# A change to a kernel

A Trainium2 kernel in raw Bass. Each change is traced through the code before it is run; then its result is given, and at the end why.

## The inputs

The reference program's inputs, by name, type and shape:

~~~text
L0_attn_hidden_states: float32 [4, 1024, 128]
L0_attn_w_q: float32 [1024, 128]
L0_attn_w_k: float32 [256, 128]
L0_attn_w_v: float32 [256, 128]
L0_attn_w_o: float32 [128, 1024]
L0_attn_w_kgen: float32 [3, 128]
L0_attn_b_kgen: float32 [3]
L0_attn_w_conv: float32 [128, 1, 3]
L0_attn_b_conv: float32 [128]
L0_ffn_Wr: float32 [128, 8]
L0_ffn_br: float32 [8]
L0_ffn_W1: float32 [8, 128, 512]
L0_ffn_b1: float32 [8, 512]
L0_ffn_W2: float32 [8, 512, 128]
L0_ffn_b2: float32 [8, 128]
L1_attn_Wqkv: float32 [1536, 128]
L1_attn_Wo: float32 [128, 512]
L1_ffn_router_w: float32 [128, 16]
L1_ffn_router_b: float32 [16]
L1_ffn_w1: float32 [16, 128, 256]
L1_ffn_b1: float32 [16, 256]
L1_ffn_w2: float32 [16, 256, 128]
L1_ffn_b2: float32 [16, 128]
~~~

## The kernel

This version passes the check below. Parts that the changes do not touch are left out, as marked.

~~~python
from contextlib import ExitStack
import numpy as np
import concourse.bass as bass
from concourse import mybir
F32, BF16, F16, U32 = (mybir.dt.float32, mybir.dt.bfloat16, mybir.dt.float16, mybir.dt.uint32)
ALU = mybir.AluOpType
ACT = mybir.ActivationFunctionType
AX = mybir.AxisListType.X
P = 128
BANK = 512
START = 1
PLACES = 2
EPS = 1e-5
def gated_layers(nc, x_in, w_q, w_k, w_v, w_o, w_kgen, b_kgen, w_conv, b_conv,
                 wr0, br0, w1_0, b1_0, w2_0, b2_0, w_qkv, w_o1, wr1, br1, w1_1, b1_1, w2_1, b2_1,
                 pos_t, out):
    B, S, C = x_in.shape
    D = 64
    NH = w_q.shape[0] // D
    NKV = w_k.shape[0] // D
    REP = NH // NKV
    T = S // P
    NT = B * T
    HALF = T // 2
    NCH = S // D
    OC = 2 * (D + 1)
    NS = 18
    E0, F0 = wr0.shape[1], w1_0.shape[2]
# ... lines 29 to 38 left out
    WCOLS = n
    ctx = ExitStack()
    with ctx:
        def sb(name, shape, dt=F32):
            return ctx.enter_context(nc.sbuf_tensor(name, shape, dt))
        def sem(name):
            return ctx.enter_context(nc.semaphore(name))
        ps = ctx.enter_context(nc.psum_tensor("ps", [P, 8, BANK], F32))
        x_sb = sb("x_sb", [P, NT, C])
        xnt = sb("xnt", [P, B, S + 2])
        big1 = sb("big1", [P, 2, 8, BANK])
        big2 = sb("big2", [P, T, NH * D])
        wt = sb("wt", [P, WCOLS])
# ... lines 52 to 55 left out
        kst2 = sb("kst2", [P, NKV, S], F16)
        vbd = sb("vbd", [P, NKV, T, OC])
# ... lines 58 to 61 left out
        spare = big3[:].rearrange("p a b -> p (a b)")
        weighted_sb = [spare[:, i * S:(i + 1) * S].rearrange("p (a b) -> p a b", b=D) for i in range(2)]
        ident = sb("ident", [P, P])
        ident_h = sb("ident_h", [P, P], BF16)
        row_chunk = sb("row_chunk", [P, 16])
        negm = [sb(f"negm_{i}", [P, HALF, 32]) for i in range(2)]
        chunk_rows = sb("chunk_rows", [P, 32])
        row_chunks = sb("row_chunks", [P, 4, P])
        zinv = sb("zinv", [P, P])
# ... lines 71 to 76 stand in the diff
        sig = sb("sig", [3, B])
        third = sb("third", [3, P])
        gate = sb("gate", [P, B])
        conv_w = sb("conv_w", [P, 3])
        conv_b = sb("conv_b", [P, 1])
        conv_wg = sb("conv_wg", [P, B, 4])
        wr0_sb = sb("wr0_sb", [P, E0])
        br0_sb = sb("br0_sb", [1, E0])
        route = sb("route", [1, B, E0])
# ... lines 86 to 92 stand in the diff
        mask_kq = sb("mask_kq", [P, P], BF16)
        wr1_sb = sb("wr1_sb", [P, E1])
        br1_sb = sb("br1_sb", [P, E1])
        b1_sb = sb("b1_sb", [P, F1 // P, E1])
        b2_sb = sb("b2_sb", [E1, C])
        share = spare[:, 2 * S:2 * S + BANK].rearrange("p (t e) -> p t e", e=E1)
        carry = spare[:, 2 * S + BANK:3 * S].rearrange("p (t e) -> p t e", e=E1)
        acc = spare[:, 3 * S:3 * S + BANK].rearrange("p (t c) -> p t c", c=C)
        top8 = spare[:, 3 * S + BANK:3 * S + BANK + NT * 8].rearrange("p (t e) -> p t e", e=8)
        def named(*names):
# ... lines 103 to 109 stand in the diff
        dve_step, centered, squared, var_ready, std_ready, normed, xt_psum, xt_copied = named(
            "dve_step", "centered", "squared", "var_ready", "std_ready", "normed", "xt_psum", "xt_copied")
# ... lines 112 to 118 stand in the diff
        s_psum, s_max, mt_psum, mt_ready = named("s_psum", "s_max", "mt_psum", "mt_ready")
        st_psum, e_ready, sum_step, sum_ready, z_psum, zinv_ready, zb_psum, p_ready = named(
# ... lines 121 to 138 left out
        flat1 = big1[:].rearrange("p a b c -> p (a b c)")
        flat2 = big2[:].rearrange("p a b -> p (a b)")
# ... lines 141 to 169 left out
        v1 = [w.rearrange("p (t f) -> p t f", t=T) for w in (vbd[:].rearrange("p k t c -> p (k t c)")[:, 0:T * BANK], spare)]
        unused = wt[:, 0:2 * S].bitcast(F16)
        qhis = [qhi[0][:], qhi[1][:], unused[:, 0:S], unused[:, S:2 * S]]
        q2s = [q2[0][:], q2[1][:], unused[:, 2 * S:3 * S], unused[:, 3 * S:4 * S]]
# ... lines 174 to 192 stand in the diff
        sums = [w[:].rearrange("p f c -> p (f c)")[:, 0:BANK] for w in att_t]
        SLOTS = B * NH * 2
        U = S // P
        MROWS = slice(D, D + 32)
# ... lines 197 to 199 left out
        W1B = S // BANK
        def wide(ap, n):
            shape = list(ap.shape) + [n]
            return ap.unsqueeze(len(ap.shape)).to_broadcast(shape)
# ... lines 204 to 206 left out
        def weights_of(h):
            return (big1[:, 0], big1[:, 1], big3[:], fourth_region)[h % 4]
        def q_place(h):
            return h % 4 // 2, slice(h % 2 * BANK, (h % 2 + 1) * BANK)
# ... lines 211 to 216 stand in the diff
            what, g, i = SHARED[h % (2 * NH)]
            b = h // (2 * NH) + (1 if h % (2 * NH) > NH else 0)
# ... lines 219 to 223 left out
        def chain(signal, ins, eng, tally):
            tally[0] += 1
            ins.then_inc(signal, 1)
            eng.wait_ge(signal, tally[0])
        def place_of(s):
            half, blk = (0, s) if s < HALF else (1, s - HALF)
            return half, blk, max(0, blk - half * HALF) * P
        def sum_count(k, s, m):
            return k * 22 + 2 * (s if s < HALF else s - 1) + m + 1
# ... lines 233 to 248 stand in the diff
            sp.dma_start(conv_w[:], w_conv.rearrange("c a k -> c (a k)")).then_inc(small_loaded, 16)
# ... lines 250 to 270 stand in the diff
            sp.wait_ge(xt_psum, 2 * B * W1B)
            sp.dma_start(up_w, w1_1.rearrange("e c f -> c e f")).then_inc(experts_loaded, 16)
            for f in range(F1 // P):
                sp.dma_start(down_w[:, :, f, :], w2_1[:, f * P:(f + 1) * P, :].rearrange("e p c -> p e c")).then_inc(experts_loaded, 16)
            for b in range(B):
                sp.wait_ge(x1_ready, (b + 1) * 2)
                sp.dma_start(out[b].rearrange("(t p) c -> p t c", p=P),
                             x_sb[:, b * T:(b + 1) * T, :]).then_inc(stored, 16)
            sp.wait_ge(stored, 16 * B)
        @block.gpsimd
        def _(pool):
            step = [0]
            chain(pool_step, nc.gpsimd.memset(ident[:], 0.0), pool, step)
            nc.gpsimd.affine_select(out=ident[:], in_=ident[:], compare_op=ALU.not_equal, fill=1.0, base=0,
# ... lines 285 to 292 stand in the diff
            chain(pool_step, nc.gpsimd.memset(mask_qk[:], 0.0), pool, step)
            chain(pool_step, nc.gpsimd.memset(mask_kq[:], 0.0), pool, step)
            nc.gpsimd.affine_select(out=mask_qk[:], in_=mask_qk[:], compare_op=ALU.is_ge, fill=MASKED, base=0,
# ... lines 296 to 302 stand in the diff
                last = nc.gpsimd.tensor_copy(wk_dup[:, kv, D:P], wk)
            last.then_inc(wk_ready, 1)
            def permute(b):
                pool.wait_ge(conv_ready, b + 1)
                if b:
                    pool.wait_ge(v_psum, b * NKV)
                nc.gpsimd.tensor_copy(hperm.rearrange("p (u c r) -> p c u r", u=U, c=NCH),
                                      hcurs[b % 2][:].rearrange("p (c u r) -> p c u r", u=U, c=NCH)).then_inc(perm_ready, 1)
# ... lines 311 to 362 left out
            for k in range(PAIRS):
# ... lines 364 to 383 left out
                sum_step1(k, 11, 0)
# ... lines 385 to 430 stand in the diff
                    act.wait_ge(q_ready, 2 * k)
# ... lines 432 to 434 left out
            def q_leading(h):
                i, cols = q_place(h)
                act.wait_ge(q_copied, h // 2 + 1)
                if h >= 4:
                    act.wait_ge(q_ready, h - 3)
                    act.wait_ge(st_psum, (h - 3) * U)
# ... lines 441 to 456 left out
            def copy_shared(h):
# ... lines 458 to 467 left out
                else:
                    act.wait_ge(v_psum, b * NKV + g + 1)
                    if b:
                        act.wait_ge(pv_psum, ((b - 1) * NH + NH // 2 + 2 * g + 2) * U)
                    nc.scalar.copy(V[:, g].rearrange("p u d -> p (u d)"), ps[:, 7, :]).then_inc(v_ready, 1)
            def output(k):
                act.wait_ge(pv_psum, (k + 1) * U)
                if k >= 2:
                    act.wait_ge(y_psum, k - 1)
                nc.scalar.mul(outs[:, k % 2], ps[:, 4, :], 1.0 / (NCH + 1e-9)).then_inc(o_ready, 1)
            for h in range(-11, SLOTS + 4):
                here = 0 <= h < SLOTS
                if 0 <= h + 1 < SLOTS:
# ... lines 481 to 486 stand in the diff
                    exps(h, 2)
# ... lines 488 to 494 left out
                if here:
                    exps(h, 6)
# ... lines 497 to 503 stand in the diff
            act.wait_ge(shifted, 1)
            nc.scalar.activation(rt[1], rt[0], ACT.Exp).then_inc(r_exp, 1)
            act.wait_ge(experts_loaded, 16 * 3)
            nc.scalar.copy(up_hi, up_w).then_inc(w_hi_ready, 1)
            nc.scalar.copy(down_hi, down_w).then_inc(w_hi_ready, 1)
# ... lines 509 to 515 left out
            with act.Fori(0, NT // 4) as k:
                for e in range(E1):
                    n = k * E1 + e
                    for f in range(F1 // P):
# ... lines 520 to 522 left out
                        nc.scalar.activation(mid1[:, e % 2, f, :], ps[:, 2 * (e % 2) + f, :], ACT.Gelu,
                                             bias=b1_sb[:, f, e:e + 1]).then_inc(up_ready, 1)
# ... lines 525 to 611 left out
        def _(dve):
            step = [0]
            dve.nop().then_inc(mid_lo_ready, PLACES)
# ... lines 615 to 676 stand in the diff
                    if b >= 2:
                        dve.wait_ge(perm_ready, b - 1)
                        dve.wait_ge(q_psum, (b - 1) * NH)
                    nc.vector.tensor_scalar(hc[:], xnt[:, b, 1:S + 1], wg(1), wg(3), ALU.mult,
                                            ALU.add).then_inc(conv_step, 1)
# ... lines 682 to 701 left out
            def invert(h):
# ... lines 703 to 705 left out
                nc.vector.reciprocal(zinv[:], z_ps).then_inc(zinv_ready, 1)
            def normalize(h, i):
                e = weights_of(h)[:, 2 * i:2 * i + 2, :]
                dve.wait_ge(zb_psum, h + 1)
                nc.vector.tensor_tensor(e, e, ps[:, 5, :].unsqueeze(1).to_broadcast([P, 2, BANK]),
                                        ALU.mult).then_inc(p_ready, 1)
# ... lines 712 to 726 stand in the diff
                    normalize(h - 2, 2)
                    normalize(h - 2, 3)
                if more:
                    maxima(h + 2, 1)
                if late:
                    invert(h - 1)
                if more:
                    maxima(h + 2, 2)
                if late:
                    normalize(h - 1, 0)
                if more:
                    maxima(h + 2, 3)
                if late:
                    normalize(h - 1, 1)
                if shared_of(h) is not None:
                    keys_rest(h)
                if h % 2 and pair_left(h) is not None and pair_left(h) % (NH // 2) == NH // 2 - 1:
                    add_gated(pair_left(h) // (NH // 2))
# ... lines 745 to 751 stand in the diff
                                        ALU.subtract).then_inc(x_lo_ready, 1)
# ... lines 753 to 759 left out
            nc.vector.tensor_tensor(rt[0], rt[0], wide(row, E1), ALU.subtract).then_inc(shifted, 1)
# ... lines 761 to 904 left out
                    add_gated1(k // 4, 0)
# ... lines 906 to 970 stand in the diff
                        pe.wait_ge(q_copied, pair_asked(s) + 1)
                        break
                for s in (h - 1, h - 2, h - 3, h - 4):
                    if shared_of(s) is not None:
                        what, b, g, i = shared_of(s)
                        if what == "key":
                            pe.wait_ge(k_ready, (b * NKV + g) * W1B + i + 1)
                        else:
                            pe.wait_ge(v_ready, b * NKV + g + 1)
# ... lines 980 to 1027 left out
            def turned_scores(h, u):
# ... lines 1029 to 1035 left out
                dst = ps[:, 2 + u % 2, :]
# ... lines 1037 to 1072 left out
            def project_output(k):
# ... lines 1074 to 1077 left out
                for t in range(HALF):
                    last = nc.tensor.matmul(ps[:, 6, t * C:(t + 1) * C], outs[:, k % 2, t * P:(t + 1) * P],
# ... lines 1080 to 1092 stand in the diff
                if 0 <= h + 1 < SLOTS:
# ... lines 1094 to 1099 stand in the diff
                if late:
# ... lines 1101 to 1106 stand in the diff
                if late:
# ... lines 1108 to 1114 left out
                    project_shared(h)
                if h % 2 and pair_left(h) is not None:
# ... lines 1117 to 1129 stand in the diff
            for n in range(NT):
# ... lines 1131 to 1153 left out
            def up(k, e, wait=True):
                for f in range(F1 // P):
                    if wait:
                        pe.wait_ge(up_ready, (k * E1 + e) * 2 + f - 3)
                    dst = ps[:, 2 * (e % 2) + f, :]
# ... lines 1159 to 1163 left out
            def down(k, e):
# ... lines 1165 to 1167 left out
                for t in range(4):
                    dst = ps[:, 4 + e % 2, t * C:(t + 1) * C]
# ... lines 1170 to 1410 left out
~~~

## The check

Each version is built for the chip and then run in the instruction-level simulator with its race detector on. The run must end, and the outputs must be finite and agree with the reference within bounds. A version can fail by a data race, a semaphore race, a deadlock, NaN or inf, wrong values, a read of memory that it has not written, or a refusal by the build. The simulator fills memory that was never written with NaN and refuses most reads of bytes that still belong to an earlier tile.

## Change 1, to the kernel above

~~~diff
--- before.py
+++ after.py
@@ -71,6 +71,7 @@
         att_t = [sb(f"att_t{i}", [P, 8, P]) for i in range(2)]
         prod = [sb(f"prod{i}", [P, C]) for i in range(2)]
         stat = sb("stat", [P, 4, NT])
+        sums_x = sb("sums_x", [P, B])
         ctx_mean = sb("ctx_mean", [P, B])
         kgen_t = sb("kgen_t", [P, 3])
         bkgen = sb("bkgen", [3, 1])
@@ -86,7 +87,7 @@
         route_max = sb("route_max", [1, B, 8])
         route_idx = sb("route_idx", [1, B, 8], U32)
         b1e = sb("b1e", [P, B, F0 // P])
-        ones_row = sb("ones_row", [1, P])
+        b2e = sb("b2e", [P, B])
         vcur = sb("vcur", [P, T, OC])
         pos2 = vcur[:].rearrange("p t c -> p (t c)")[:, 0:S]
         mask_qk = sb("mask_qk", [P, P], BF16)
@@ -103,7 +104,7 @@
             return [sem(name) for name in names]
         x_loaded = [sem(f"x_loaded{b}") for b in range(B)]
         expert_loaded = [sem(f"expert_loaded{b}") for b in range(B)]
-        weights_loaded, small_loaded, stored = named("weights_loaded", "small_loaded", "stored")
+        qkv_loaded, weights_loaded, small_loaded, stored = named("qkv_loaded", "weights_loaded", "small_loaded", "stored")
         ident_ready, pool_step, consts_ready, spread_ready, zeros_ready, chunks_ready = named(
             "ident_ready", "pool_step", "consts_ready", "spread_ready", "zeros_ready", "chunks_ready")
         w_psum, w_copied = named("w_psum", "w_copied")
@@ -112,7 +113,8 @@
         ctx_ready, dyn_psum, sig_ready, gate_psum, route_psum, route_ready = named(
             "ctx_ready", "dyn_psum", "sig_ready", "gate_psum", "route_psum", "route_ready")
         conv_ready, conv_step = named("conv_ready", "conv_step")
-        f1_psum, f1_ready, f2_psum, g_ready = named("f1_psum", "f1_ready", "f2_psum", "g_ready")
+        f1_psum, f1_ready, f2_psum, gt_ready, gx_psum, g_ready, gates_ready = named(
+            "f1_psum", "f1_ready", "f2_psum", "gt_ready", "gx_psum", "g_ready", "gates_ready")
         wk_ready, perm_ready, k_psum, k_hi, k_ready, v_psum, v_ready, q_psum, q_copied, q_hi, q_ready = named(
             "wk_ready", "perm_ready", "k_psum", "k_hi", "k_ready", "v_psum", "v_ready", "q_psum", "q_copied", "q_hi",
             "q_ready")
@@ -174,19 +176,19 @@
         zinv1 = wk_dup[:].rearrange("p k c -> p (k c)")
         ones_half = wq_dup[0][:, 0:D]
         sums1 = [[att_t[half][:].rearrange("p f c -> p (f c)")[:, m * BANK:(m + 1) * BANK] for m in range(2)] for half in range(2)]
-        xn = big1[:].rearrange("p a b c -> p (a b c)")[:, 0:NT * C].rearrange("p (t c) -> p t c", c=C)
-        sq = big1[:].rearrange("p a b c -> p (a b c)")[:, NT * C:2 * NT * C].rearrange("p (t c) -> p t c", c=C)
+        xn = flat1[:, 0:NT * C].rearrange("p (t c) -> p t c", c=C)
+        sq = vbd[:].rearrange("p k t c -> p (k t c)")[:, 0:NT * C].rearrange("p (t c) -> p t c", c=C)
         wraw = big2[:].rearrange("p a b -> p (a b)")[:, 0:WCOLS]
         fourth_region = flat2[:, 0:T * BANK].rearrange("p (u q) -> p u q", q=BANK)
         V = flat2[:, T * BANK:T * BANK + NKV * T * D].rearrange("p (g u d) -> p g u d", g=NKV, d=D)
         outs = flat2[:, 12 * BANK:14 * BANK].rearrange("p (a q) -> p a q", a=2)
         far_keys = flat2[:, 14 * BANK:16 * BANK].bitcast(F16).rearrange("p (g k) -> p g k", g=NKV)
         q_whole = flat2[:, 14 * BANK:16 * BANK].rearrange("p (a q) -> p a q", a=2)
-        hmids = [w.rearrange("p (f t) -> p f t", f=F0 // P) for w in (spare, flat2[:, 0:F0 // P * S])]
+        hmids = [spare[:, i * F0 // P * BANK:(i + 1) * F0 // P * BANK].rearrange("p (f t) -> p f t", f=F0 // P) for i in range(2)]
+        gates_t = [flat1[:, i * BANK:(i + 1) * BANK] for i in range(2)]
         experts = flat1[:, NT * C:NT * C + 2 * B * F0].rearrange("p (w b f) -> p w b f", w=2, b=B)
         w1e = experts[:, 0]
         w2e = experts[:, 1].rearrange("p b (n c) -> p b n c", c=C)
-        b2e = att_t[0][0:1, 0:B, :]
         g_all = vbd[:].rearrange("p k t c -> p (k t c)")[:, 0:NT * C].rearrange("p (t c) -> p t c", c=C)
         hcurs = [hcur, hcur_odd]
         hperm = pos2
@@ -211,6 +213,13 @@
         SHARED = {1: ("key", 2, 1), 3: ("value", 1, 0), 5: ("key", 3, 0), 7: ("key", 3, 1), 9: ("value", 2, 0),
                   11: ("value", 3, 0), 21: ("key", 0, 0), 23: ("key", 0, 1), 25: ("key", 1, 0), 27: ("key", 1, 1),
                   29: ("value", 0, 0), 31: ("key", 2, 0)}
+        UP_AT = {(-11, 2): (1, 0), (-11, 3): (1, 1), (-8, 0): (2, 0), (-8, 1): (2, 1), (-8, 2): (3, 0), (-8, 3): (3, 1),
+                 (-6, 0): (4, 0), (-6, 1): (4, 1), (-5, 0): (5, 0), (-5, 1): (5, 1), (-4, 2): (6, 0), (-4, 3): (6, 1),
+                 (-2, 0): (7, 0), (-2, 1): (7, 1)}
+        DOWN_AT = {(-10, 0): (0, 0), (-10, 1): (0, 1), (-9, 0): (1, 0), (-9, 1): (1, 1), (-7, 1): (2, 0), (-7, 2): (2, 1),
+                   (-6, 2): (3, 0), (-6, 3): (3, 1), (-4, 0): (4, 0), (-4, 1): (4, 1), (-3, 1): (5, 0), (-3, 2): (5, 1),
+                   (-2, 2): (6, 0), (-2, 3): (6, 1), (-1, 1): (7, 0), (-1, 2): (7, 1)}
+        TURN_AT = {(-9, 2): 0, (-7, 0): 1, (-5, 2): 2, (-3, 0): 3, (-3, 3): 4, (-1, 0): 5, (-1, 1): 6, (-1, 3): 7}
         def shared_of(h):
             if h % (2 * NH) not in SHARED:
                 return None
@@ -233,16 +242,20 @@
         block = ctx.enter_context(nc.Block())
         @block.sync
         def _(sp):
-            for b in range(B):
+            def load_x(b):
                 sp.dma_start(x_sb[:, b * T:(b + 1) * T, :],
                              x_in[b].rearrange("(t p) c -> p t c", p=P)).then_inc(x_loaded[b], 16)
-            for name, w in names:
+            def load_weight(name, w, signal):
                 dst = wraw[:, col[name]:col[name] + w.shape[0] * w.shape[1] // C]
                 if w.shape[1] == C:
                     sp.dma_start(dst.rearrange("p (n c) -> p n c", c=C),
-                                 w.rearrange("(n p) c -> p n c", p=P)).then_inc(weights_loaded, 16)
+                                 w.rearrange("(n p) c -> p n c", p=P)).then_inc(signal, 16)
                 else:
-                    sp.dma_start(dst, w).then_inc(weights_loaded, 16)
+                    sp.dma_start(dst, w).then_inc(signal, 16)
+            load_x(0)
+            for name, w in names[:3]:
+                load_weight(name, w, qkv_loaded)
+            load_x(1)
             sp.dma_start(kgen_t[:], w_kgen.rearrange("k c -> c k"),
                          allow_slow_non_contiguous=True).then_inc(small_loaded, 16)
             sp.dma_start(bkgen[:], b_kgen.rearrange("(k a) -> k a", a=1)).then_inc(small_loaded, 16)
@@ -250,21 +263,25 @@
             sp.dma_start(conv_b[:], b_conv.rearrange("(c a) -> c a", a=1)).then_inc(small_loaded, 16)
             sp.dma_start(wr0_sb[:], wr0).then_inc(small_loaded, 16)
             sp.dma_start(br0_sb[:], br0.rearrange("(a e) -> a e", a=1)).then_inc(small_loaded, 16)
+            load_x(2)
+            load_x(3)
+            for name, w in names[3:]:
+                load_weight(name, w, weights_loaded)
             sp.dma_start(wr1_sb[:], wr1).then_inc(pos_loaded, 16)
             sp.dma_start(br1_sb[:], br1.rearrange("(a e) -> a e", a=1).to_broadcast([P, E1])).then_inc(pos_loaded, 16)
             sp.dma_start(b2_sb[:], b2_1).then_inc(pos_loaded, 16)
             for f in range(F1 // P):
                 sp.dma_start(b1_sb[:, f, :], b1_1[:, f * P:(f + 1) * P].rearrange("e p -> p e"),
                              allow_slow_non_contiguous=True).then_inc(pos_loaded, 16)
-            sp.wait_ge(var_ready, B)
-            sp.wait_ge(route_ready, 1)
             for b in range(B):
+                sp.wait_ge(route_ready, b + 1)
                 e = sp.value_load(route_idx[0:1, b, 0:1], min_val=0, max_val=E0 - 1)
                 sp.dma_start(w1e[:, b, :], w1_0[e]).then_inc(expert_loaded[b], 16)
                 sp.dma_start(w2e[:, b], w2_0[e].rearrange("(n p) c -> p n c", p=P)).then_inc(expert_loaded[b], 16)
                 sp.dma_start(b1e[:, b, :], b1_0[e].rearrange("(n p) -> p n", p=P),
                              allow_slow_non_contiguous=True).then_inc(expert_loaded[b], 16)
-                sp.dma_start(b2e[:, b, :], b2_0[e].rearrange("(a c) -> a c", a=1)).then_inc(expert_loaded[b], 16)
+                sp.dma_start(b2e[:, b:b + 1], b2_0[e].rearrange("(n p) -> p n", p=P),
+                             allow_slow_non_contiguous=True).then_inc(expert_loaded[b], 16)
             sp.wait_ge(x_ready, B * 2)
             sp.dma_start(pos2[0:D, :], pos_t).then_inc(pos_loaded, 16)
             sp.dma_start(pos2[D:P, :], pos_t).then_inc(pos_loaded, 16)
@@ -285,8 +302,7 @@
                                     pattern=[[-1, P]], channel_multiplier=1).then_inc(ident_ready, 1)
             nc.gpsimd.memset(xnt[:, :, 0:1], 0.0)
             nc.gpsimd.memset(xnt[:, :, S + 1:S + 2], 0.0)
-            nc.gpsimd.memset(third[:], 1.0 / 3.0)
-            nc.gpsimd.memset(ones_row[:], 1.0).then_inc(consts_ready, 1)
+            nc.gpsimd.memset(third[:], 1.0 / 3.0).then_inc(consts_ready, 1)
             nc.gpsimd.memset(kst2[:], 0.0)
             nc.gpsimd.memset(q2[0][:], 0.0)
             nc.gpsimd.memset(q2[1][:], 0.0).then_inc(zeros_ready, 1)
@@ -296,7 +312,7 @@
                                     pattern=[[-1, P]], channel_multiplier=1)
             chain(pool_step, nc.gpsimd.affine_select(out=mask_kq[:], in_=mask_kq[:], compare_op=ALU.is_ge, fill=MASKED,
                                                      base=0, pattern=[[1, P]], channel_multiplier=-1), pool, step)
-            pool.wait_ge(w_copied, WCOLS // BANK)
+            pool.wait_ge(w_copied, 3)
             for kv in range(NKV):
                 wk = wt[:, col["k"] + kv * D:col["k"] + (kv + 1) * D]
                 nc.gpsimd.tensor_copy(wk_dup[:, kv, 0:D], wk)
@@ -385,46 +401,66 @@
                 sum_step1(k, 11, 1)
         @block.scalar
         def _(act):
-            def norm_act(L):
-                for b in range(B):
-                    act.wait_ge(centered, L * B + b + 1)
-                    nc.scalar.activation(sq[:, b * T:(b + 1) * T, :], xn[:, b * T:(b + 1) * T, :],
-                                         ACT.Square).then_inc(squared, 1)
-                for b in range(B):
-                    act.wait_ge(var_ready, L * B + b + 1)
-                    nc.scalar.activation(stat[:, 3, b * T:(b + 1) * T], stat[:, 2, b * T:(b + 1) * T],
-                                         ACT.Sqrt).then_inc(std_ready, 1)
-                for u in range(B * W1B):
+            def square(L, b):
+                act.wait_ge(centered, L * B + b + 1)
+                nc.scalar.activation(sq[:, b * T:(b + 1) * T, :], xn[:, b * T:(b + 1) * T, :],
+                                     ACT.Square).then_inc(squared, 1)
+            def root(L, b):
+                act.wait_ge(var_ready, L * B + b + 1)
+                nc.scalar.activation(stat[:, 3, b * T:(b + 1) * T], stat[:, 2, b * T:(b + 1) * T],
+                                     ACT.Sqrt).then_inc(std_ready, 1)
+            def copy_x(L, b):
+                for u in range(b * W1B, (b + 1) * W1B):
                     act.wait_ge(xt_psum, L * B * W1B + u + 1)
-                    nc.scalar.copy(xnt[:, u // W1B, bass.ds(1 + u % W1B * BANK, BANK)], ps[:, u % 2, :]).then_inc(xt_copied, 1)
-            norm_act(0)
-            for u in range(WCOLS // BANK):
+                    nc.scalar.copy(xnt[:, b, bass.ds(1 + u % W1B * BANK, BANK)], ps[:, u % 2, :]).then_inc(xt_copied, 1)
+            def copy_weights(u):
                 act.wait_ge(w_psum, u + 1)
-                nc.scalar.copy(wt[:, u * BANK:(u + 1) * BANK], ps[:, 2 + u % 2, :]).then_inc(w_copied, 1)
-            act.wait_ge(dyn_psum, 1)
-            act.wait_ge(small_loaded, 16 * 6)
-            nc.scalar.activation(sig[:], ps[0:3, 4, 0:B], ACT.Sigmoid, bias=bkgen[:, 0:1]).then_inc(sig_ready, 1)
+                nc.scalar.copy(wt[:, u * BANK:(u + 1) * BANK], ps[:, 2 if u % 2 == 0 else 6, :]).then_inc(w_copied, 1)
+            def sigmoids(i):
+                some = slice(0, 1) if i == 0 else slice(1, B)
+                act.wait_ge(dyn_psum, i + 1)
+                act.wait_ge(route_psum, i + 1)
+                act.wait_ge(small_loaded, 16 * 6)
+                nc.scalar.activation(sig[:, some], ps[0:3, 3, some], ACT.Sigmoid, bias=bkgen[:, 0:1]).then_inc(sig_ready, 1)
+            def hidden(i, part):
+                b = i // W1B
+                if part == 0:
+                    act.wait_ge(expert_loaded[b], 64)
+                    if i >= 2:
+                        act.wait_ge(f2_psum, i - 1)
+                for f in range(2 * part, 2 * part + 2):
+                    act.wait_ge(f1_psum, 4 * i + f + 1)
+                    nc.scalar.activation(hmids[i % 2][:, f, :], ps[:, 4 + f % 2, :], ACT.Relu,
+                                         bias=b1e[:, b, f:f + 1]).then_inc(f1_ready, 1)
+            def gate_half(i):
+                act.wait_ge(f2_psum, i + 1)
+                if i >= 2:
+                    act.wait_ge(gx_psum, i - 1)
+                nc.scalar.activation(gates_t[i % 2], ps[:, 6, :], ACT.Silu, bias=b2e[:, i // W1B:i // W1B + 1]).then_inc(gt_ready, 1)
+            def fill(h, q):
+                if (h, q) in UP_AT:
+                    hidden(*UP_AT[h, q])
+                if (h, q) in DOWN_AT and DOWN_AT[h, q][1] == 1:
+                    gate_half(DOWN_AT[h, q][0])
+            square(0, 0)
+            copy_weights(0)
+            copy_weights(1)
+            copy_weights(2)
+            root(0, 0)
+            square(0, 1)
+            copy_x(0, 0)
+            root(0, 1)
+            copy_x(0, 1)
+            sigmoids(0)
+            square(0, 2)
+            for u in range(3, WCOLS // BANK):
+                copy_weights(u)
+            hidden(0, 0)
+            root(0, 2)
+            hidden(0, 1)
+            square(0, 3)
+            copy_x(0, 2)
             act.wait_ge(zeros_ready, 1)
-            def gated(b):
-                def hidden(u):
-                    f, half = u // W1B, u % W1B
-                    if u == 0:
-                        act.wait_ge(expert_loaded[b], 64)
-                        if b >= 2:
-                            act.wait_ge(f2_psum, (b - 1) * T)
-                    act.wait_ge(f1_psum, b * U + u + 1)
-                    nc.scalar.activation(hmids[b % 2][:, f, half * BANK:(half + 1) * BANK], ps[:, 4 + u % 2, :], ACT.Relu,
-                                         bias=b1e[:, b, f:f + 1]).then_inc(f1_ready, 1)
-                def gate_tile(t):
-                    act.wait_ge(f2_psum, (b - 1) * T + t + 1)
-                    nc.scalar.activation(g_all[:, (b - 1) * T + t, :], ps[:, 2 + t % 2, 0:C], ACT.Silu).then_inc(g_ready, 1)
-                for i in range(U):
-                    if b < B:
-                        hidden(i)
-                    if b > 0:
-                        gate_tile(i)
-            for b in range(B + 1):
-                gated(b)
             def whole_queries(k):
                 act.wait_ge(q_psum, k + 1)
                 if k:
@@ -481,6 +517,13 @@
                     max_rows(h + 1)
                 if 0 <= h + 3 < SLOTS:
                     q_leading(h + 3)
+                if h == -10:
+                    root(0, 3)
+                    copy_x(0, 3)
+                if h == -9:
+                    sigmoids(1)
+                fill(h, 0)
+                fill(h, 1)
                 if here:
                     exps(h, 0)
                     exps(h, 1)
@@ -497,7 +540,14 @@
                     exps(h, 7)
                 if pair_asked(h) is not None:
                     whole_queries(pair_asked(h))
-            norm_act(1)
+                fill(h, 2)
+                fill(h, 3)
+            for b in range(B):
+                square(1, b)
+            for b in range(B):
+                root(1, b)
+            for b in range(B):
+                copy_x(1, b)
             for b in range(B):
                 act.wait_ge(xt_copied, B * W1B + (b + 1) * W1B)
                 nc.scalar.copy(x_hi[:, b * S:(b + 1) * S], xnt[:, b, 1:S + 1]).then_inc(x_hi_ready, 1)
@@ -615,62 +665,46 @@
             dve.nop().then_inc(acc_ready, PLACES * 4)
             def do(ins):
                 chain(dve_step, ins, dve, step)
-            dve.wait_ge(ident_ready, 1)
-            do(nc.vector.tensor_copy(ident_h[:], ident[:]))
-            do(nc.vector.tensor_reduce(row_chunk[:], ident[:].rearrange("p (s c) -> p c s", c=16), AX, ALU.add))
-            for i in range(2):
-                nc.vector.tensor_reduce(chunk_rows[:, i * 16:(i + 1) * 16], ident[:].rearrange("p (c r) -> p c r", c=16), AX,
-                                        ALU.add)
-            for j in range(4):
-                last = nc.vector.tensor_copy(row_chunks[:, j, :].rearrange("p (c r) -> p c r", c=16),
-                                             wide(ident[:, 32 * j:32 * j + 16], P // 16))
-            for i in range(2):
-                last = nc.vector.memset(negm[i][:], 0.0)
-            last.then_inc(chunks_ready, 1)
-            do(nc.vector.tensor_scalar(row_chunk[:], row_chunk[:], 2.0, None, ALU.mult))
-            dve.wait_ge(zeros_ready, 1)
-            for kv in range(NKV):
-                last = nc.vector.tensor_copy(kst2[MROWS, kv, :].rearrange("p (u c r) -> p u c r", u=U, c=NCH),
-                                             wide(row_chunk[MROWS, :].unsqueeze(1).to_broadcast([32, U, NCH]), P // NCH))
-            last.then_inc(spread_ready, 1)
-            def norm_dve(L):
-                bs = lambda b: slice(b * T, (b + 1) * T)
-                for b in range(B):
-                    if L == 0:
-                        dve.wait_ge(x_loaded[b], 16)
-                    do(nc.vector.tensor_reduce(stat[:, 0, bs(b)], x_sb[:, bs(b), :], AX, ALU.add))
-                    do(nc.vector.tensor_scalar(stat[:, 1, bs(b)], stat[:, 0, bs(b)], 1.0 / C, None, ALU.mult))
-                    nc.vector.tensor_tensor(xn[:, bs(b), :], x_sb[:, bs(b), :], wide(stat[:, 1, bs(b)], C),
-                                            ALU.subtract).then_inc(centered, 1)
-                for b in range(B):
-                    dve.wait_ge(squared, L * B + b + 1)
-                    do(nc.vector.tensor_reduce(stat[:, 0, bs(b)], sq[:, bs(b), :], AX, ALU.add))
-                    nc.vector.tensor_scalar(stat[:, 2, bs(b)], stat[:, 0, bs(b)], 1.0 / C, EPS, ALU.mult,
-                                            ALU.add).then_inc(var_ready, 1)
-                for b in range(B):
-                    dve.wait_ge(std_ready, L * B + b + 1)
-                    do(nc.vector.reciprocal(stat[:, 0, bs(b)], stat[:, 3, bs(b)]))
-                    dve.wait_ge(centered, L * B + b + 1)
-                    nc.vector.tensor_tensor(xn[:, bs(b), :], xn[:, bs(b), :], wide(stat[:, 0, bs(b)], C),
-                                            ALU.mult).then_inc(normed, 1)
-            norm_dve(0)
-            for b in range(B):
+            def centre(L, b):
+                tiles = slice(b * T, (b + 1) * T)
+                if L == 0:
+                    dve.wait_ge(x_loaded[b], 16)
+                do(nc.vector.tensor_reduce(stat[:, 0, tiles], x_sb[:, tiles, :], AX, ALU.add))
+                do(nc.vector.tensor_scalar(stat[:, 1, tiles], stat[:, 0, tiles], 1.0 / C, None, ALU.mult))
+                nc.vector.tensor_tensor(xn[:, tiles, :], x_sb[:, tiles, :], wide(stat[:, 1, tiles], C),
+                                        ALU.subtract).then_inc(centered, 1)
+            def variance(L, b):
+                tiles = slice(b * T, (b + 1) * T)
+                dve.wait_ge(squared, L * B + b + 1)
+                do(nc.vector.tensor_reduce(stat[:, 0, tiles], sq[:, tiles, :], AX, ALU.add))
+                nc.vector.tensor_scalar(stat[:, 2, tiles], stat[:, 0, tiles], 1.0 / C, EPS, ALU.mult,
+                                        ALU.add).then_inc(var_ready, 1)
+            def rescale(L, b):
+                tiles = slice(b * T, (b + 1) * T)
+                dve.wait_ge(std_ready, L * B + b + 1)
+                do(nc.vector.reciprocal(stat[:, 0, tiles], stat[:, 3, tiles]))
+                dve.wait_ge(centered, L * B + b + 1)
+                nc.vector.tensor_tensor(xn[:, tiles, :], xn[:, tiles, :], wide(stat[:, 0, tiles], C),
+                                        ALU.mult).then_inc(normed, 1)
+            def context(b):
                 dve.wait_ge(xt_copied, W1B * (b + 1))
-                do(nc.vector.tensor_reduce(stat[:, 1, b:b + 1], xnt[:, b, 1:S + 1], AX, ALU.add))
-            nc.vector.tensor_scalar(ctx_mean[:], stat[:, 1, 0:B], 1.0 / S, None, ALU.mult).then_inc(ctx_ready, 1)
-            dve.wait_ge(route_psum, 1)
-            for b in range(B):
-                do(nc.vector.tensor_tensor(route[:, b, :], ps[0:1, 5, b * E0:(b + 1) * E0], br0_sb[:], ALU.add))
+                do(nc.vector.tensor_reduce(sums_x[:, b:b + 1], xnt[:, b, 1:S + 1], AX, ALU.add))
+                nc.vector.tensor_scalar(ctx_mean[:, b:b + 1], sums_x[:, b:b + 1], 1.0 / S, None, ALU.mult).then_inc(ctx_ready, 1)
+            def choose(b):
+                dve.wait_ge(route_psum, 1 if b == 0 else 2)
+                if b:
+                    dve.wait_ge(sig_ready, 2)
+                do(nc.vector.tensor_tensor(route[:, b, :], ps[0:1, 3 if b else 7, 16 + b * E0:16 + (b + 1) * E0], br0_sb[:], ALU.add))
                 do(nc.vector.max(route_max[:, b, :], route[:, b, :]))
-                last = nc.vector.max_index(route_idx[:, b, :], route_max[:, b, :], route[:, b, :])
-                if b < B - 1:
-                    do(last)
-            last.then_inc(route_ready, 1)
-            dve.wait_ge(gate_psum, 1)
-            do(nc.vector.tensor_copy(gate[:], ps[:, 4, 8:8 + B]))
-            for b in range(B):
-                do(nc.vector.tensor_scalar(conv_wg[:, b, 0:3], conv_w[:], gate[:, b:b + 1], None, ALU.mult))
-                do(nc.vector.tensor_tensor(conv_wg[:, b, 3:4], conv_b[:], gate[:, b:b + 1], ALU.mult))
+                nc.vector.max_index(route_idx[:, b, :], route_max[:, b, :], route[:, b, :]).then_inc(route_ready, 1)
+            def gate_taps(i):
+                some = slice(0, 1) if i == 0 else slice(1, B)
+                dve.wait_ge(gate_psum, i + 1)
+                nc.vector.tensor_copy(gate[:, some], ps[:, 3, 8 + some.start:8 + some.stop]).then_inc(gates_ready, 1)
+                dve.wait_ge(gates_ready, i + 1)
+                for b in range(some.start, some.stop):
+                    do(nc.vector.tensor_scalar(conv_wg[:, b, 0:3], conv_w[:], gate[:, b:b + 1], None, ALU.mult))
+                    do(nc.vector.tensor_tensor(conv_wg[:, b, 3:4], conv_b[:], gate[:, b:b + 1], ALU.mult))
             def convolve(b, k):
                 wg, hc = lambda k: conv_wg[:, b, k:k + 1], hcurs[b % 2]
                 if k == 0:
@@ -712,15 +746,66 @@
             def add_gated(n):
                 tiles = slice(n * HALF, (n + 1) * HALF)
                 dve.wait_ge(y_psum, (n + 1) * NH // 2)
+                dve.wait_ge(g_ready, n + 1)
                 nc.vector.tensor_tensor(g_all[:, tiles, :], ps[:, 6, :].rearrange("p (t c) -> p t c", c=C),
                                         g_all[:, tiles, :], ALU.mult).then_inc(prod_ready, 1)
                 dve.wait_ge(prod_ready, n + 1)
                 nc.vector.tensor_tensor(x_sb[:, tiles, :], x_sb[:, tiles, :], g_all[:, tiles, :], ALU.add).then_inc(x_ready, 1)
+            def gate_tiles(i):
+                dve.wait_ge(gx_psum, i + 1)
+                dve.wait_ge(var_ready, i // W1B + 1)
+                nc.vector.tensor_copy(g_all[:, i * HALF:(i + 1) * HALF, :].rearrange("p t c -> p (t c)"),
+                                      ps[:, 2 + i % 2, :]).then_inc(g_ready, 1)
+            dve.wait_ge(ident_ready, 1)
+            centre(0, 0)
+            do(nc.vector.tensor_reduce(row_chunk[:], ident[:].rearrange("p (s c) -> p c s", c=16), AX, ALU.add))
+            do(nc.vector.tensor_scalar(row_chunk[:], row_chunk[:], 2.0, None, ALU.mult))
+            for i in range(2):
+                nc.vector.tensor_reduce(chunk_rows[:, i * 16:(i + 1) * 16], ident[:].rearrange("p (c r) -> p c r", c=16), AX,
+                                        ALU.add)
+            variance(0, 0)
+            centre(0, 1)
+            rescale(0, 0)
+            variance(0, 1)
+            rescale(0, 1)
+            context(0)
+            choose(0)
+            centre(0, 2)
+            gate_taps(0)
             for k in range(3):
                 convolve(0, k)
-            dve.wait_ge(g_ready, NT)
+            variance(0, 2)
+            rescale(0, 2)
+            centre(0, 3)
+            for j in range(4):
+                last = nc.vector.tensor_copy(row_chunks[:, j, :].rearrange("p (c r) -> p c r", c=16),
+                                             wide(ident[:, 32 * j:32 * j + 16], P // 16))
+            for i in range(2):
+                last = nc.vector.memset(negm[i][:], 0.0)
+            last.then_inc(chunks_ready, 1)
             for h in range(-11, SLOTS + 6):
                 more, late, later = 0 <= h + 2 < SLOTS, 0 <= h - 1 < SLOTS, 0 <= h - 2 < SLOTS
+                if h == -10:
+                    variance(0, 3)
+                    rescale(0, 3)
+                    context(1)
+                    context(2)
+                    context(3)
+                if h == -8:
+                    choose(1)
+                    choose(2)
+                    choose(3)
+                    gate_taps(1)
+                if h == -6:
+                    do(nc.vector.tensor_copy(ident_h[:], ident[:]))
+                    dve.wait_ge(zeros_ready, 1)
+                    for kv in range(NKV):
+                        last = nc.vector.tensor_copy(kst2[MROWS, kv, :].rearrange("p (u c r) -> p u c r", u=U, c=NCH),
+                                                     wide(row_chunk[MROWS, :].unsqueeze(1).to_broadcast([32, U, NCH]), P // NCH))
+                    last.then_inc(spread_ready, 1)
+                for q in range(4):
+                    if (h, q) in TURN_AT:
+                        gate_tiles(TURN_AT[h, q])
                 if more:
                     maxima(h + 2, 0)
                 if later:
@@ -745,7 +830,12 @@
                 if 0 < h < SLOTS - 2 * NH and h % (2 * NH) in range(NH - 3, NH):
                     convolve(h // (2 * NH) + 1, h % (2 * NH) - NH + 3)
             dve.wait_ge(x_ready, B * 2)
-            norm_dve(1)
+            for b in range(B):
+                centre(1, b)
+            for b in range(B):
+                variance(1, b)
+            for b in range(B):
+                rescale(1, b)
             for b in range(B):
                 dve.wait_ge(x_hi_ready, b + 1)
                 nc.vector.tensor_tensor(x_lo[:, b * S:(b + 1) * S], xnt[:, b, 1:S + 1], x_hi[:, b * S:(b + 1) * S],
@@ -906,65 +996,74 @@
         @block.tensor
         def _(pe):
             pe.nop().then_inc(down_psum, PLACES)
-            def norm_pe(L):
-                for u in range(B * W1B):
-                    pe.wait_ge(normed, L * B + u // W1B + 1)
+            def turn_x(L, b):
+                for u in range(b * W1B, (b + 1) * W1B):
+                    pe.wait_ge(normed, L * B + b + 1)
                     if u >= 2:
                         pe.wait_ge(xt_copied, L * B * W1B + u - 1)
                     for i in range(4):
                         last = nc.tensor.transpose(ps[:, u % 2, i * P:(i + 1) * P], xn[:, u * 4 + i, :], ident[:])
                     last.then_inc(xt_psum, 1)
-            pe.wait_ge(ident_ready, 1)
-            norm_pe(0)
-            pe.wait_ge(weights_loaded, 16 * len(names))
-            for u in range(WCOLS // BANK):
+            def turn_weights(u):
                 if u >= 2:
                     pe.wait_ge(w_copied, u - 1)
                 for i in range(4):
                     k = (u * 4 + i) * P
-                    last = nc.tensor.transpose(ps[:, 2 + u % 2, i * P:(i + 1) * P], wraw[:, k:k + P], ident[:])
+                    last = nc.tensor.transpose(ps[:, 2 if u % 2 == 0 else 6, i * P:(i + 1) * P], wraw[:, k:k + P], ident[:])
                 last.then_inc(w_psum, 1)
-            pe.wait_ge(ctx_ready, 1)
-            pe.wait_ge(small_loaded, 16 * 6)
-            pe.wait_ge(consts_ready, 1)
-            nc.tensor.matmul(ps[0:3, 4, 0:B], kgen_t[:], ctx_mean[:], start=True, stop=True).then_inc(dyn_psum, 1)
-            for b in range(B):
-                last = nc.tensor.matmul(ps[0:1, 5, b * E0:(b + 1) * E0], ctx_mean[:, b:b + 1], wr0_sb[:],
-                                        start=True, stop=True)
-            last.then_inc(route_psum, 1)
-            pe.wait_ge(sig_ready, 1)
-            nc.tensor.matmul(ps[:, 4, 8:8 + B], third[:], sig[:], start=True, stop=True).then_inc(gate_psum, 1)
-            pe.wait_ge(xt_copied, B * W1B)
-            pe.wait_ge(w_copied, WCOLS // BANK)
-            pe.wait_ge(conv_ready, 1)
-            def gated(b):
-                def hidden(u):
-                    f, half = u // W1B, u % W1B
-                    if u == 0:
-                        pe.wait_ge(expert_loaded[b], 64)
-                    if b * U + u >= 2:
-                        pe.wait_ge(f1_ready, b * U + u - 1)
-                    nc.tensor.matmul(ps[:, 4 + u % 2, :], w1e[:, b, f * P:(f + 1) * P],
+            def ask(i):
+                some = range(0, 1) if i == 0 else range(1, B)
+                pe.wait_ge(ctx_ready, some.stop)
+                if i:
+                    pe.wait_ge(gates_ready, i)
+                nc.tensor.matmul(ps[0:3, 3, some.start:some.stop], kgen_t[:], ctx_mean[:, some.start:some.stop], start=True,
+                                 stop=True).then_inc(dyn_psum, 1)
+                for b in some:
+                    last = nc.tensor.matmul(ps[0:1, 3 if i else 7, 16 + b * E0:16 + (b + 1) * E0], ctx_mean[:, b:b + 1], wr0_sb[:],
+                                            start=True, stop=True)
+                last.then_inc(route_psum, 1)
+            def spread_gate(i):
+                some = range(0, 1) if i == 0 else range(1, B)
+                pe.wait_ge(sig_ready, i + 1)
+                pe.wait_ge(route_ready, some.stop)
+                nc.tensor.matmul(ps[:, 3, 8 + some.start:8 + some.stop], third[:], sig[:, some.start:some.stop], start=True,
+                                 stop=True).then_inc(gate_psum, 1)
+            def hidden(i, part):
+                b, half = i // W1B, i % W1B
+                if part == 0:
+                    pe.wait_ge(expert_loaded[b], 64)
+                for f in range(2 * part, 2 * part + 2):
+                    n = 4 * i + f
+                    if n >= 2:
+                        pe.wait_ge(f1_ready, n - 1)
+                    nc.tensor.matmul(ps[:, 4 + f % 2, :], w1e[:, b, f * P:(f + 1) * P],
                                      xnt[:, b, 1 + half * BANK:1 + (half + 1) * BANK], start=True,
                                      stop=True).then_inc(f1_psum, 1)
-                def gate_tile(t):
-                    n, hm = (b - 1) * T + t, hmids[(b - 1) % 2]
-                    if t == 0:
-                        pe.wait_ge(f1_ready, b * U)
-                    if n >= 2:
-                        pe.wait_ge(g_ready, n - 1)
-                    for f in range(F0 // P):
-                        nc.tensor.matmul(ps[:, 2 + t % 2, 0:C], hm[:, f, t * P:(t + 1) * P], w2e[:, b - 1, f, :],
-                                         start=(f == 0), stop=False)
-                    nc.tensor.matmul(ps[:, 2 + t % 2, 0:C], ones_row[:], b2e[:, b - 1, :], start=False,
-                                     stop=True).then_inc(f2_psum, 1)
-                for i in range(U):
-                    if b < B:
-                        hidden(i)
-                    if b > 0:
-                        gate_tile(i)
-            for b in range(B + 1):
-                gated(b)
+            def gate_half(i, part):
+                if part == 0 and i:
+                    pe.wait_ge(gt_ready, i)
+                pe.wait_ge(f1_ready, 4 * i + 2 * part + 2)
+                for f in range(2 * part, 2 * part + 2):
+                    last = nc.tensor.matmul(ps[:, 6, :], w2e[:, i // W1B, f, :], hmids[i % 2][:, f, :],
+                                            start=(f == 0), stop=(f == F0 // P - 1))
+                if part:
+                    last.then_inc(f2_psum, 1)
+            def turn_gate(i):
+                pe.wait_ge(gt_ready, i + 1)
+                if i == 1:
+                    pe.wait_ge(gates_ready, 2)
+                if i >= 2:
+                    pe.wait_ge(g_ready, i - 1)
+                for t in range(4):
+                    last = nc.tensor.transpose(ps[:, 2 + i % 2, t * P:(t + 1) * P], gates_t[i % 2][:, t * P:(t + 1) * P], ident[:])
+                last.then_inc(gx_psum, 1)
+            def fill(h, q):
+                if (h, q) in TURN_AT:
+                    turn_gate(TURN_AT[h, q])
+                if (h, q) in UP_AT:
+                    hidden(*UP_AT[h, q])
+                if (h, q) in DOWN_AT:
+                    gate_half(*DOWN_AT[h, q])
             def bank_free(h):
                 for s in (h - 1, h - 2):
                     if pair_asked(s) is not None:
@@ -1080,13 +1179,43 @@
                                             wt[:, col["o"] + f * P:col["o"] + (f + 1) * P],
                                             start=(f == 0 and t == 0), stop=(f == NH // 2 - 1 and t == HALF - 1))
                 last.then_inc(y_psum, 1)
+            pe.wait_ge(ident_ready, 1)
+            pe.wait_ge(qkv_loaded, 16 * 3)
+            turn_weights(0)
+            turn_weights(1)
+            turn_weights(2)
+            turn_x(0, 0)
+            turn_x(0, 1)
+            pe.wait_ge(small_loaded, 16 * 6)
+            pe.wait_ge(consts_ready, 1)
+            ask(0)
+            pe.wait_ge(weights_loaded, 16 * 3)
+            turn_weights(3)
+            turn_weights(4)
+            turn_weights(5)
+            spread_gate(0)
+            turn_weights(6)
+            turn_weights(7)
+            turn_weights(8)
+            hidden(0, 0)
+            hidden(0, 1)
+            turn_x(0, 2)
+            pe.wait_ge(w_copied, WCOLS // BANK)
             pe.wait_ge(wk_ready, 1)
-            pe.wait_ge(spread_ready, 1)
-            pe.wait_ge(chunks_ready, 1)
-            pe.wait_ge(zeros_ready, 1)
-            pe.wait_ge(g_ready, NT)
             for h in range(-11, SLOTS + 6):
                 here, more, late = 0 <= h < SLOTS, 0 <= h + 2 < SLOTS, 0 <= h - 1 < SLOTS
+                if h == -10:
+                    turn_x(0, 3)
+                if h == -9:
+                    ask(1)
+                if h == -8:
+                    spread_gate(1)
+                if h == -1:
+                    pe.wait_ge(spread_ready, 1)
+                    pe.wait_ge(chunks_ready, 1)
+                    pe.wait_ge(zeros_ready, 1)
+                if h == 0:
+                    pe.wait_ge(g_ready, B * W1B)
                 if here:
                     turned_scores(h, 0)
                     turned_scores(h, 1)
@@ -1094,6 +1223,7 @@
                     turn_maxima(h + 1)
                 if more:
                     scores(h + 2, 1)
+                fill(h, 0)
                 quarter(h, 0)
                 quarter(h, 1)
                 quarter(h, 2)
@@ -1101,6 +1231,7 @@
                     sum_chunks(h - 1)
                 if more:
                     scores(h + 2, 2)
+                fill(h, 1)
                 if here:
                     turned_scores(h, 2)
                     turned_scores(h, 3)
@@ -1117,13 +1248,16 @@
                     project_output(pair_left(h))
                 if pair_asked(h) is not None:
                     queries(h)
+                fill(h, 2)
                 if here:
                     turned_scores(h, 6)
                     turned_scores(h, 7)
                 if 0 <= h + 3 < SLOTS:
                     scores(h + 3, 0)
+                fill(h, 3)
                 quarter(h, 3)
-            norm_pe(1)
+            for b in range(B):
+                turn_x(1, b)
             pe.wait_ge(xt_copied, 2 * B * W1B)
             pe.wait_ge(pos_loaded, 16 * 7)
             tile = lambda n: xnt[:, n // T, 1 + n % T * P:1 + (n % T + 1) * P]
~~~

### Trace

1. Hunks in order.
 - New SBUF `sums_x` and `b2e` [P, B]; `ones_row` removed.
 - Semaphores `qkv_loaded`, `gt_ready`, `gx_psum`, `gates_ready` are new.
 - `sq` moves to `vbd`; `hmids` become two quarters of `spare`; `gates_t` takes flat1 0:1024; the old `b2e` on `att_t[0]` goes.
 - UP_AT, DOWN_AT and TURN_AT tables appear.
 - Loads are reordered; expert loads wait per batch on `route_ready`.
 - Pool: `consts_ready` moves to `third`; `wk_dup` waits for `w_copied` 3.
 - Scalar, vector and tensor: the startup is cut into pieces interleaved with the attention prologue, h from -11. Banks 0/1 hold xT, 2/6 weights, 3 and 7 routing, 4/5 hidden, 6 gate, 2/3 turned gate.

2. Sizes. `xn` is NT*C floats. Reshaping "p (t c)" of BANK into c=C with HALF tiles, and U = S // P = T = 8, S = 1024, W1B = 2, B = 4, NT = 32, C = 128. `xn` is flat1[0:4096], and `experts` is flat1[4096:4096+8*F0]; F0/P = 4 gives 8192 in all, which is big1's 2*8*512. `vbd` holds NKV*T*OC = 4*8*130 = 4160 ≥ 4096, so `sq` fits. `hmids` take spare 0:2048 and 2048:4096.

3. `sq` and `g_all` share `vbd`. `gate_tiles(i)` writes tiles 4i..4i+3, which belong to batch i//2. It waits `var_ready, i // W1B + 1`, and variance for that batch reads the same tiles. That closes write-after-read. In layer 1, `square` writes `sq` after `centered` of layer 1, which DVE issues after `x_ready` = 8, so `g_all` reads are complete.

4. `gates_t` lies on flat1[0:1024], which is `xn` of batch 0 (tiles 0-7). The last reader of that is `turn_x(0, 0)`. The first `gate_half(0)` on ACT is at (-10,1), after ACT's `copy_x(0, 0)`, which waited `xt_psum` 2. The reads are over. But at h ≥ 0, big1[:,0] becomes `weights_of(0)`: all of flat1[0:4096]. Its writer, `exps(0, ..)`, needs scores, and PE waits `g_ready, 8` at h = 0 before its `turned_scores(0, 0)`. Does any score at h = -2 or -1 lead to an exp? `scores(h + 2, ·)` goes to PSUM; exp at `here` requires the turned scores. `weights_of(1)` is big1[:,1], the expert weights, later still. `spare` 0:4096 is big3, slot 2; later too.

5. Transposed weights. `wraw` is flat2 0:WCOLS; copies are nine groups, 4608 columns. turn_weights 0..2 need q, k, v at columns in `names` order. The three names give q 1024? NH = 16 from wq: with `big2` [P, T, NH*D] and T*BANK + NKV*T*D + ... ≤ 16*BANK = 8192, NH*D = 1024, so w_q is 1024 columns (two groups), w_k and w_v 256 each (one group together). Three groups, 1536 columns, if the names begin q, k, v; `names` is left out. The remaining 3072 columns belong to other names, loaded under `weights_loaded` 16*3, which presumes six names. 1024 for o leaves 2048 for the rest such as w_qkv and w_o1; consistent. Pool reading `wk` at `w_copied` 3 fits.

6. PSUM banks at startup. Bank 2/6: `turn_weights(u)` waits `w_copied, u-1`; ACT copies in order. Bank 3: `ask(0)` writes 3 and 7. `sigmoids(0)` waits both `dyn_psum` and `route_psum` 1, so ACT's read of bank 3 does not meet the bank 7 matmul. `choose(0)` reads bank 7 on DVE. `spread_gate(0)` writes bank 3 after `sig_ready` 1. `gate_taps(0)` reads bank 3 after `gate_psum` 1. `ask(1)` waits `gates_ready` 1. `choose(1..3)` read bank 3 after `sig_ready` 2, and `spread_gate(1)` waits `route_ready` 4. `gate_taps(1)` reads next.

7. Bank 3 next: `turn_gate(i)` writes 2 + i%2. `turn_gate(0)` at (-9,2): bank 2, last read by `copy_weights(8)`; PE waited `w_copied` 9. `turn_gate(1)` at (-7,0) waits `gates_ready` 2. `turn_gate(2)` waits `g_ready` 1. Bank 6: `gate_half(0, 0)` at (-10,0) follows `copy_weights(7)`, also covered by `w_copied` 9.

8. Banks 4/5. `hidden(i, part)` with n = 4i+f waits `f1_ready, n-1`, and ACT reads in the same f order. Does attention use banks 4, 5, 6, 7 in the prologue? `project_shared` uses bank 7, as `copy_shared` reads ps[:, 7]. `shared_of(-11)`: -11 % 32 = 21, key (0,0). Bank 7's last prior use is `choose(0)`'s DVE read. PE `spread_gate(0)` waited `route_ready` 1, which is that chain's last instruction. Covered. Whole queries at h around -3 or so: the bank is left out; `bank_free` handles bank 7 only by shared and asked pairs, suggesting queries share bank 7.

9. Bank 2/3 against scores: `turned_scores` uses 2 + u%2 from h = 0, after `g_ready` 8. `scores(h+2, ·)` starts at h = -2 (and `scores(h+3, 0)` at h = -3). Their banks, with `turn_maxima`, are partly left out; banks 0/1 are the remaining pair. `turn_x(0, 3)` in bank 0/1 ends at h = -10, `copy_x(0, 3)` on ACT at h = -10, while PE reaches scores at h = -3. Is the read ordered? `ask(1)` at h = -9 waits `ctx_ready` 4, hence `xt_copied` 8. Closed.

10. Bank 6 against `project_output`: y at later h; `gate_half(7, 1)` at (-1,2), read by ACT `gate_half(7)`, and `g_ready` 8 follows its transpose. Closed.

11. DVE order against deadlock. PE: ask(0), weights 3-8, `hidden(0, 0)`, which needs `expert_loaded[0]`, needing `route_ready` 1 from `choose(0)`. `choose(0)` comes after `context(0)`, needing `copy_x(0, 0)`, in order on ACT. ACT: `sigmoids(0)`, `square(0, 2)` needs `centre(0, 2)` after `choose(0)`; fine. PE `spread_gate(0)` needs `sig_ready` 1. `hidden(0, 0)` on ACT, then `root(0, 2)` needs `variance(0, 2)`, after `gate_taps(0)` and three `convolve(0, ·)`; all are fed. `turn_x(0, 2)` needs `rescale(0, 2)`. PE waits `wk_ready`; pool supplies it after `w_copied` 3.

12. Pool order: `zeros_ready` then masks then `wk_dup`, then `permute(0)` on `conv_ready` 1. ACT waits `zeros_ready` before the loop. At h = -11: PE `fill(-11, 2)` is `hidden(1, 0)`; ACT `fill(-11, 2)` alike. PE `project_shared(-11)` key (0,0): ACT `copy_shared` sits in the loop before fill 2. DVE at h = -11 does `keys_rest(-11)`.

13. h = -10: DVE `variance(0, 3)` needs `square(0, 3)`, done before ACT's loop. `rescale` needs `root(0, 3)`, ACT at h = -10. PE's `turn_x(0, 3)` waits `normed` 4. DVE `context(3)` needs `xt_copied` 8. ACT `copy_x(0, 3)` precedes its fills. No cycle. h = -9: PE `ask(1)`; ACT `sigmoids(1)` waits it. DVE at -9: `TURN_AT[(-9, 2)]` makes `gate_tiles(0)`, needing PE `turn_gate(0)`, needing `gt_ready` 1 from ACT at (-10,1). PE h = -8: `spread_gate(1)` needs `route_ready` 4, DVE h = -8. `hidden(2, 0)` at (-8,0) needs `expert_loaded[1]`, fed by `route_ready` 2.

14. `hmids` reuse: ACT `hidden(i, 0)` waits `f2_psum, i-1`. `hidden(2, 0)` at (-8,0) needs `gate_half(0, 1)` at (-10,1): met. `hidden(7)` at (-2,0) needs `f2_psum` 6 from `gate_half(5, 1)` at (-3,2): met. At (-6,2) `gate_half(3, 0)` waits `f1_ready` 14, i = 3 up at (-8,2..3): met. PE `gate_half(7, 0)` at (-1,1) waits `gt_ready` 7, ACT's at (-2,3): met. PE `turn_gate(7)` at (-1,3) waits `gt_ready` 8 and `g_ready` 6: met.

15. `spare` also holds `weighted_sb` and `v1`, used later. `expert_loaded` 64 is four DMAs of 16; `b2e` is [P,1] from C = 128: (n p), n = 1. Legal. Expert DMA into `experts` no longer waits `var_ready`, since `sq` left big1; no prior occupant remains. `b1e` is separate.

16. `xnt` edges: `hidden` reads columns 1..S, `convolve` reads 0 and S+1, pool memsets. Their order formerly passed through `consts_ready`, on which PE waits before `ask(0)`; DVE's `choose(0)` waits `route_psum` 1, so `convolve(0, ·)` is after it. `small_loaded` for `br0_sb` and `conv_w` follows PE's wait likewise. But `third` alone carries the increment, after the `xnt` memsets; pool instructions complete in one queue as before.

17. `ident_h` is written by DVE at h = -6; `spread_ready` follows in order on DVE, and PE waits it at h = -1. First reader of `ident_h` on PE: would scores at h = -3 or -2 use it? PE `scores(h + 3, 0)` at h = -3 and `scores(h + 2, 1)` at h = -2 precede the wait at h = -1. Whether they read `kst2`, `q2` or `mask_qk` through `ident_h` is open here; the bodies are left out.

18. Does another wait order those? `kst2` MROWS rows, written by DVE at h = -6, belong to the stationary stack that turned scores use together with `negm`-derived rows; `MROWS` carries maxima, which the row-wise `scores` do not yet have. For the mask, PE's own `turn_gate(5)` at (-1,0) is too late, but `turn_gate(4)` at (-3,3) waits `g_ready` 3, from DVE `gate_tiles(2)` at (-5,2), after h = -6 on DVE's in-order stream with `ident_h` chained through `dve_step`. However (-3,3) follows `scores(0, 0)` at h = -3 in program order. `turn_gate(3)` at (-3,0) waits `g_ready` 2, `gate_tiles(1)` at (-7,0), before h = -6. So `scores(0, 0)` is ordered by `q_ready` or `k_ready` instead. `keys_rest(-5)` on DVE (-5 % 32 = 27, key (1,1)) gives k readiness after h = -6, and whole-query handling for pair 0 likewise falls late, so query waits probably cover it.

19. `negm` is first read on PE in `turn_maxima(0)` at h = -1, PE after its waits; ACT `max_rows(0)` at h = -1 needs PE's output. `maxima(0, ·)` on DVE is in-queue.

20. Forecast: no certain fault is found. The riskiest new access is PE's use of late-written `kst2` in the first turned scores; the explicit h = -1 waits appear to cover it. The second is `gates_t` over `xn`, closed by ACT's own `xt_psum` wait. A pass is the forecast, with a race as the main alternative.

Verdict before the run: it passes the check (chance of passing: 66 in 100).

### Result

The version deadlocked.

~~~text
DeadlockException: Deadlock detected!
simulate(): machine quiescent with 13 timeline(s) still parked — deadlock:
  Core 0: PE waits for DVE, DVE waits for PE.
  The program has branches, so an instruction said to be still to come may never run.
  Core 0: PE is stuck at I-17878 (Matmult, kernel.py:1117): s_max (Sem155) is 4 and must be >= 5. DVE I-12534 (TensorReduce, kernel.py:734) would add 1, but comes 6 instructions after I-12525, where DVE is stuck; 507 more instructions would add to it.
  Core 0: DVE is stuck at I-12525 (EventSemaphore, just before kernel.py:757): gx_psum (Sem140) is 5 and must be >= 6. PE I-17885 (Matmult, kernel.py:1058) would add 1, but comes 6 instructions after I-17878, where PE is stuck; 2 more instructions would add to it.
  Core 0: ACT is stuck at I-4560 (TensorCopy, kernel.py:500): k_psum (Sem145) is 4 and must be >= 5. PE I-17906 (Matmult, kernel.py:1
~~~

## Trying a fix

PE is stuck on `s_max` 4, needing 5; DVE is stuck on `gx_psum` 5, needing 6. The message is cut inside its ACT line. Each slot has four maxima, so 4 is slot 0 done and 5 is `maxima(1, 0)`. At h = -1 PE runs `scores(1, 1)`, likely the stuck Matmult, before `fill(h, 0)` issues `turn_gate(5)`. DVE runs the new `TURN_AT` loop first: `gate_tiles(5)` waits `gx_psum` 6, and `maxima(1, 0)` stands behind it. Each waits for the other. Tiles 6 and 7 have the same slip, since `scores(1, 2)` and `scores(2, 0)` precede their transposes. DVE must run its maxima before these copies. Moving the whole loop behind `maxima(h + 2, 3)` cures all three; earlier turns have no maxima beside them.

~~~diff
--- before.py
+++ after.py
@@ -804,7 +804,4 @@
                                                      wide(row_chunk[MROWS, :].unsqueeze(1).to_broadcast([32, U, NCH]), P // NCH))
                     last.then_inc(spread_ready, 1)
-                for q in range(4):
-                    if (h, q) in TURN_AT:
-                        gate_tiles(TURN_AT[h, q])
                 if more:
                     maxima(h + 2, 0)
@@ -824,4 +821,7 @@
                 if late:
                     normalize(h - 1, 1)
+                for q in range(4):
+                    if (h, q) in TURN_AT:
+                        gate_tiles(TURN_AT[h, q])
                 if shared_of(h) is not None:
                     keys_rest(h)
~~~

At h = -1 DVE now finishes `maxima(1, 0)` to `maxima(1, 3)`, so PE passes its scores and reaches `turn_gate(5)` to `turn_gate(7)`. The last needs `g_ready` 6, which `gate_tiles(5)` gives without a cycle. Only h = -1 changes order, and `keys_rest` still follows the copies. No space or count changes. The remaining risk is a race or wrong value from h = 0 onward, which the deadlock may have hidden; a pass is more likely. Chance of passing: 74 in 100.

The patched version passed the check.

The run confirms that the cycle is gone. On a chip the patched version was not run. The patch cures the fault and keeps the interleaving. "DVE must run its maxima before these copies" is too strong: `gate_tiles(5)` could stand directly after `maxima(1, 0)`, so the patch puts it later than the cycle requires. That the stuck Matmult is `scores(1, 1)`, and which wait each part of `scores` makes, was inferred, since those lines are left out.

## Why change 1 failed

The rule is that an in-order stream cannot reach an increment queued behind a wait it cannot pass. It comes from the code, and the Trainium skill's page on debugging hangs names unsatisfiable semaphore waits as a cause, so a chip would hang too (not run). Before the change `g_ready, NT` was awaited ahead of both loops and ACT drained the gate tiles, so DVE's one wait for the gate tiles came before its loop, and nothing that ended it needed a maximum.

The trace in hindsight. Step 14 went wrong. It closed `turn_gate(7)` with "waits `gt_ready` 8 and `g_ready` 6: met", but `g_ready` 6 comes from `gate_tiles(5)`, the very instruction DVE could not finish. Steps 12 and 13 followed the trips only from -11 to -8, where no `maxima` runs, and step 19 passed over the maxima with "in-queue". No step ran DVE's trip -1, the first in which `TURN_AT` entries and maxima meet.

Step 1's "two quarters of `spare`" was also false, though without effect on the result: by the ranges in steps 2 and 4, 0:2048 and 2048:4096 are the two halves of it.

Step 16's "complete in one queue as before" cited nothing. The Trainium skill's GPSIMD page says consecutive Pool instructions are not a barrier between cores, and that completion needs all eight. That does not make the step false: the patched version keeps those lines and passes.

To carry over. When work is interleaved into per-trip loops on two engines, list each engine's order within every kind of trip where old and new work meet, and check that a drain another engine needs is not queued behind a wait for that engine's later output.
